# A change to a kernel

A Trainium2 kernel in raw Bass for eight cores. Each change is traced through the code before it is run; then its result is given, and at the end why.

## The inputs

From the reference program:

~~~python
kernel_name = 'mk_macaron_d1_jaxref_1024_7c04f3'
~~~

The reference program's inputs, by name, type and shape, before any split over the cores:

~~~text
L0_attn_x: float32 [16, 2048, 1024]
L0_attn_Wq: float32 [1024, 1024]
L0_attn_Wk: float32 [1024, 1024]
L0_attn_Wv: float32 [1024, 1024]
L0_attn_Wproj: float32 [1024, 1024]
L0_attn_lq1: float32 [64]
L0_attn_lk1: float32 [64]
L0_attn_lq2: float32 [64]
L0_attn_lk2: float32 [64]
L0_ffn_Wq: float32 [1024, 1024]
L0_ffn_bq: float32 [1024]
L0_ffn_Wk: float32 [1024, 1024]
L0_ffn_bk: float32 [1024]
L0_ffn_Wv: float32 [1024, 1024]
L0_ffn_bv: float32 [1024]
L0_ffn_Wr: float32 [1024, 16]
L0_ffn_br: float32 [16]
L0_ffn_Wo: float32 [256, 1024]
L0_ffn_bo: float32 [1024]
~~~

## The kernel

This version passes the check below. Parts that the changes do not touch are left out, as marked.

~~~python
import itertools
import math
import numpy as np
import ml_dtypes
import concourse.bass as bass
import concourse.mybir as mybir
from concourse.bass_utils import run_bass_kernel_spmd
F32 = mybir.dt.float32
BF16 = mybir.dt.bfloat16
U32 = mybir.dt.uint32
AF = mybir.ActivationFunctionType
ALU = mybir.AluOpType
AX = mybir.AxisListType
S = 2048
D = 1024
NT = 16
NC = 8
NB = 2
HD = 64
NH = 8
FK = 4
# ... lines 22 to 27 left out
def _rope_tables():
    dim = HD
    inv_freq = 1.0 / 10000.0 ** (np.arange(0, dim, 2, dtype=np.float32) / dim)
    t = np.arange(S, dtype=np.float32)
    freqs = np.outer(t, inv_freq)
    return np.cos(freqs).astype(np.float32), np.sin(freqs).astype(np.float32)
def _consts():
# ... lines 35 to 43 left out
    c["router"] = np.concatenate([
        (h[:, None] < h[None, :]).astype(np.float32), np.eye(16, dtype=np.float32),
        np.tile(np.arange(FK, dtype=np.float32)[None, :], (16, 1)), np.ones((16, 128), np.float32),
# ... lines 47 to 52 left out
        self.at = None
    def on(self, sem):
        self.count[sem.name] = self.count.get(sem.name, 0) + 1
        self.at = (sem, self.count[sem.name])
        return sem, 1
class Mem:
    def __init__(self, nc):
        self.x_io = nc.dram_tensor("x", [NB * S, D], F32, kind="ExternalInput").ap()
        self.y_io = nc.dram_tensor("y", [NB * S, D], F32, kind="ExternalOutput").ap()
# ... lines 62 to 73 left out
        self.qhat_d = nc.dram_tensor("qhat_d", [S, D], BF16, kind="Internal").ap()
        self.khat_d = nc.dram_tensor("khat_d", [S, D], BF16, kind="Internal").ap()
        self.vhat_d = nc.dram_tensor("vhat_d", [S, NH * 129], BF16, kind="Internal").ap()
        sbuf = lambda n, s, d: nc.alloc_sbuf_tensor(n, list(s), d).ap()
        self.x_res = sbuf("x_res", [128, NT * D], F32)
        self.reg_a = sbuf("reg_a", [128, NC * S], BF16)
# ... lines 80 to 82 left out
        self.vstrips = sbuf("vstrips", [128, 4160], BF16)
# ... lines 84 to 89 left out
        self.pt = sbuf("pt", [128, 2048], BF16)
        self.zstrip = sbuf("zstrip", [128, NT * 256], BF16)
# ... lines 92 to 105 left out
        ps = nc.alloc_psum_tensor("ps", [128, 4096], F32).ap()
        self.pb = [ps[:, i * 512:(i + 1) * 512] for i in range(8)]
        self.pwide = [ps[:, i * 1024:(i + 1) * 1024] for i in range(4)]
        self.psc = self.pwide[1:4]
# ... lines 110 to 115 left out
        self.ones16 = self.c32[:, 16:32]
        st = self.stats
        self.ln_mr, self.ln_lv, self.ln_r = (st[:, c0:c0 + 16] for c0 in (104, 120, 288))
# ... lines 119 to 122 left out
        vs = self.vstrips.bitcast(F32)
        self.acc = (self.scr2, vs[:, 0:1024])
# ... lines 125 to 129 left out
        (self.r_l1, self.r_l2, self.r_l, self.r_nmx, self.r_gt, self.r_eq, self.r_rank, self.r_sel, self.r_z, self.r_rz,
         self.r_ec, self.r_ds, self.r_ge, self.r_rg, self.r_gate, self.r_nws) = (col(488 + i) for i in range(16))
        self.r_hot, self.r_hotg = col(504, 4), col(508, 4)
        self.r_junk, self.r_junk2, self.r_diag, self.r_row = (col(512 + 16 * i, 16) for i in range(4))
        self.r_l1b, self.r_l12 = col(293), col(294)
        zf = self.zstrip.bitcast(F32)
        self.r_wrT = (self.scr[0:16, :], vs[0:16, 1024:2048])
        self.r_prod = zf[0:16, 0:1024]
        self.bo_row = (self.reg_a.bitcast(F32)[0:1, 4096:5120], self.big_b.bitcast(F32)[0:1, 0:1024])
# ... lines 139 to 146 stand in the diff
        self.ln_slots = (self.vprod2[:, 0:D], self.vprod[:, 0:D])
        self.ln_first_slots = [self.qk_strm[:, i * D:(i + 1) * D] for i in range(8)]
        scr12 = self.scr12.bitcast(BF16)
        self.p_ffn = ([scr12[:, i * 1024:(i + 1) * 1024] for i in range(4)] + [self.pt[:, 0:1024], self.pt[:, 1024:2048]],
                      [self.reg_a[:, i * 1024:(i + 1) * 1024] for i in range(6)])
        self.q_turned = [self.qk_strm[:, i * 1024:(i + 1) * 1024] for i in range(4)] + [
            self.wo[:, i * 1024:(i + 1) * 1024] for i in range(2)]
        self.mean_tmp = [self.wo.bitcast(F32)[:, i * 256:(i + 1) * 256] for i in range(2)]
        self.z_tiles = [self.zstrip[:, i * 1024:(i + 1) * 1024] for i in range(4)]
# ... lines 156 to 161 left out
        self.x_early = [ra[:, c0:c0 + D] for c0 in (3072, 5120, 6144, 7168)]
        a = nc.alloc_semaphore
        self.d_setup = a("d_setup")
        self.d_rope = a("d_rope")
        self.d_x = [a(f"d_x{i}") for i in range(NT)]
        self.d_early = [a(f"d_early{i}") for i in range(NT - EARLY_FROM)]
        self.d_y = [a(f"d_y{i}") for i in range(NT)]
        self.d_ln = [a(f"d_ln{i}") for i in range(2)]
        self.d_first = [a(f"d_first{i}") for i in range(8)]
# ... lines 171 to 177 stand in the diff
        self.d_qk = [a(f"d_qk{i}") for i in range(4)]
        self.d_v = [a(f"d_v{i}") for i in range(2)]
        self.d_qT = [a(f"d_qT{i}") for i in range(6)]
        self.d_vl = [a(f"d_vl{i}") for i in range(4)]
        self.d_zT = [a(f"d_zT{i}") for i in range(2)]
        self.d_wp = a("d_wp")
        self.dve = a("dve")
        self.act = a("act")
        self.pool = a("pool")
# ... lines 187 to 191 left out
        for n in ("diag", "row", "nmx", "soft", "hot", "idx", "rows", "ds", "ge", "sum", "hotg", "hotb", "cols", "gb",
# ... lines 193 to 196 left out
        self.fs, self.fe, self.fa, self.ff, self.fo, self.fr = a("fs"), a("fe"), a("fa"), a("ff"), a("fo"), a("fr")
# ... lines 198 to 205 left out
    def pair_weights(self, w, hp):
        c0 = (2 * w + hp) * S
        return self.reg_a[:, c0:c0 + 1024]
    def values(self, kt):
        return self.big_b[:, kt * V_COLS:kt * V_COLS + NH * 129]
    def ln2_turned(self, tt):
        if tt >= 9:
            return self.reg_a.rearrange("p (c t) -> p c t", c=NC)[:, :, tt * 128:(tt + 1) * 128]
        at = self.pt[:, (tt - 7) * 1024:(tt - 6) * 1024] if tt >= 7 else self.values(NT - 1 - tt)[:, 0:1024]
        return at.rearrange("p (c t) -> p c t", c=NC)
    def ln_input(self, L, i):
        tt = ln_tile(L, i)
        return self.x_early[tt - EARLY_FROM] if L == 3 and tt >= EARLY_FROM else self.x_tile(tt)
# ... lines 219 to 226 stand in the diff
    (NH - 1, p, side) for side in range(2) for p in range(NH)]
CORE_BLOCKS = [(i, kt) for i, (d, p, side) in enumerate(CORE_TILES) for kt in range(QT_PAIRS[d][side] + 1)]
CORE_GROUPS = len(CORE_BLOCKS) // GROUP
PAIR_GROUPS = CORE_GROUPS // NH
VALUE_LOADS = [(0, 0), (0, 3), (0, 7), (1, 12)]
QUARTERS = 4 * NT
OUT_LAG = 12
LAST = 16 * (NH - 1)
LAST_QUARTERS = dict(zip((0, 2, 4, 5, 6, 7, 8, 9, 10, 11, 12, 13), range(8 * (NH - 1) - OUT_LAG, QUARTERS - 8)))
MEANS_BESIDE = 12
LAST_PIECES = {s: [j] for j, s in enumerate((1, 3, 5, 7, 8, 11, 12, 13, 14), 8 * (NH - 3) - 5)}
# ... lines 238 to 245 left out
    d, p, side = CORE_TILES[i]
# ... lines 247 to 253 left out
    d, p, side = CORE_TILES[i]
# ... lines 255 to 258 left out
def tiles_from(n):
    return [i for i, kt in group_blocks(CORE_BLOCKS, n) if kt == 0] if n >= 0 else []
def group_blocks(blocks, n):
    return blocks[n * GROUP:(n + 1) * GROUP]
CORE_RING = [("scores", 0), ("scores", 1), ("scores", 2)]
for _n in range(0, CORE_GROUPS, 2):
    CORE_RING += [("scores", _m) for _m in (_n + 3, _n + 4) if _m < CORE_GROUPS]
    CORE_RING += [("out", quarter_before(_i)) for _m in (_n - 1, _n) for _i in tiles_from(_m)
                  if quarter_before(_i) is not None]
CORE_RING += [("out", quarter_before(_i)) for _i in tiles_from(CORE_GROUPS - 1) if quarter_before(_i) is not None]
LATE_QUARTERS = range(sum(kind == "out" for kind, _ in CORE_RING), QUARTERS)
CORE_RING += [("out", _e) for _e in LATE_QUARTERS]
CORE_AT = {e: i for i, e in enumerate(CORE_RING)}
# ... lines 272 to 279 stand in the diff
NEXT_ORDER = list(range(EARLY_FROM, NT)) + list(range(EARLY_FROM))
ONES = [(i, i + 1) for i in range(NT)]
TWOS = [(i, i + 2) for i in range(0, NT, 2)]
LN_GROUPS = [g for b in range(NB) for g in (TWOS[:7] + ONES[14:] if b else ONES, TWOS, TWOS[:7] + ONES[14:])]
def rstd_count(L, tt):
    return sum(len(g) for g in LN_GROUPS[:L]) + sum(lo <= tt for lo, hi in LN_GROUPS[L])
# ... lines 286 to 292 stand in the diff
    return k.ln_slots[i % 2] if L else k.ln_first_slots[i % 8]
def ln_landed(k, L, i):
    return (k.d_ln[i % 2], 16 * (8 * (L - 1) + i // 2 + 1)) if L else (k.d_first[i % 8], 16 * (i // 8 + 1))
def ln_tile(L, i):
    if L % 3 == 2:
        return QT_ORDER[i]
    return NEXT_ORDER[i] if L == 3 else i
def pe_program(t, k):
    for b in range(NB):
# ... lines 302 to 307 left out
def pe_means(t, k, R, lo, hi):
    L = 3 * (R // 2) + 2
    for o in range(lo, hi):
        t.wait_ge(k.s_rstd, rstd_count(L, o))
        rstd = k.ln_r[:, o:o + 1].broadcast_to([128, 16])
        for half in range(2):
            i = t.matmul(k.pb[half][0:16, 0:512], rstd, k.x_tile(QT_ORDER[o])[:, half * 512:(half + 1) * 512],
                         start=False, stop=(o == NT - 1))
            if o == NT - 1:
                i.then_inc((k.s_half, k.s_mean)[half], 1)
def pe_router(t, k, R):
    r = k.route
    small = k.pb[5]
    one16, one128 = k.r_one[:, 0:16], k.r_one
    if R == 0:
        for tt in range(NT):
            t.wait_ge(k.s_rstd, tt + 1)
            rstd = k.ln_r[:, tt:tt + 1].broadcast_to([128, 16])
            for half in range(2):
                i = t.matmul(k.pb[6 + half][0:16, 0:512], rstd, k.x_tile(tt)[:, half * 512:(half + 1) * 512],
                             start=(tt == 0), stop=(tt == NT - 1))
        i.then_inc(k.s_mean, 1)
    elif R % 2 == 0:
        t.wait_ge(k.s_acc, 16)
        for half in range(2):
            i = t.matmul(k.pb[6 + half][0:16, 0:512], k.ones16, k.acc[R % 2][:, half * 512:(half + 1) * 512],
                         start=True, stop=True)
        i.then_inc(k.s_mean, 1)
    t.wait_ge(k.s_mr, R + 1)
    t.matmul(small[0:16, 0:1], k.ones16, k.mr_col, start=True, stop=True).then_inc(k.s_mean, 1)
    t.matmul(small[0:16, 16:32], one16, k.r_diag, start=True, stop=True)._wait_ge(r["diag"], R + 1).then_inc(r["row"], 1)
    t.matmul(k.pb[4][:, 0:4], k.r_h128, k.r_hot, start=True, stop=True)._wait_ge(r["hot"], R + 1).then_inc(r["idx"], 1)
    t.matmul(small[0:16, 32:33], one16, k.r_ge, start=True, stop=True)._wait_ge(r["ge"], R + 1).then_inc(r["sum"], 1)
    cols = k.pb[6]
    for i in range(3):
        t.matmul(cols[:, 4 + 4 * i:8 + 4 * i], k.r_bias[i], k.r_hot, start=True, stop=True)
    t.matmul(cols[:, 0:4], one128, k.r_hotg, start=True, stop=True)._wait_ge(r["hotg"], R + 1).then_inc(r["cols"], 1)
LN2_RUNS = [[(0, 4)], [(4, 7), (7, 8)], [(8, 9), (9, 12)], [(12, 16)]]
def ln2_run(k, ch, lo, hi):
    if hi - lo == 1:
        return k.ln2_turned(lo)[:, ch, :]
    if lo >= 9:
        return k.reg_a[:, ch * S + lo * 128:ch * S + hi * 128]
    return k.big_b.rearrange("p (t c) -> p t c", t=NT)[:, NT - hi:NT - lo, ch * 128:(ch + 1) * 128][:, ::-1, :]
def pe_ffn_qkv(t, k, f, L):
    second = f % 2
    for u, (w, hp, qb) in enumerate(itertools.product(range(2), range(2), range(4))):
        if qb == 0:
            t.wait_ge(k.wpair, 4 * f + 2 * w + hp + 1)
        if w == 0 and hp == 0 and L:
# ... lines 358 to 364 left out
        if u == 4:
            t.wait_ge(k.d_wo, 16 * (f + 1))
            t.wait_ge(k.route["gbv"], f + 1)
            for half in range(2):
                for h in range(2):
                    i = t.matmul(k.pb[6 + half][0:1, 0:512], k.gbv[:, h:h + 1],
                                 k.wo[:, h * 1024 + half * 512:h * 1024 + (half + 1) * 512],
                                 start=(h == 0), stop=(h == 1))
            i.then_inc(k.route["crow"], 1)
        if u == 6:
            t.wait_ge(k.route["crow_ev"], f + 1)
            for half in range(2):
                i = t.matmul(k.pb[6 + half], k.ones_row_f32, k.bo_row[second][:, half * 512:(half + 1) * 512],
                             start=True, stop=True)
            i.then_inc(k.route["bias"], 1)
        for ch in range(NC):
            wp = k.pair_weights(w, hp)[:, ch * 128:(ch + 1) * 128]
            if second:
                for lo, hi in LN2_RUNS[qb]:
                    i = t.matmul(k.pb[u % 4][:, (lo - 4 * qb) * 128:(hi - 4 * qb) * 128], wp, ln2_run(k, ch, lo, hi),
                                 start=(ch == 0 and lo == 4 * qb), stop=(ch == NC - 1 and hi == 4 * qb + 4))
            else:
                i = t.matmul(k.pb[u % 4], wp, k.big_b[:, ch * S + qb * 512:ch * S + (qb + 1) * 512],
                             start=(ch == 0), stop=(ch == NC - 1))
# ... lines 389 to 392 left out
    for tt in range(NT):
# ... lines 394 to 397 left out
        for ch in range(NC):
            normed = k.ln2_turned(tt)[:, ch, :] if second else k.big_b[:, ch * S + tt * 128:ch * S + (tt + 1) * 128]
            i = t.matmul(k.pb[tt % 4][:, 0:256], normed,
                         wv[:, :, ch * 64:(ch + 1) * 64], start=(ch == 0), stop=(ch == NC - 1))
        i.then_inc(k.fv, 1)
    t.wait_ge(k.fv_ev, 16 * (f + 1))
    t.wait_ge(k.vinit, f + 1)
def ffn_released(t, k, f, at):
    if at < 2:
        return
    if at == 2:
        t.wait_ge(k.xb, 16 * (f + 1))
        return
    kind, n = FFN_RING[at - 3]
# ... lines 412 to 453 stand in the diff
        for m in (n + 3, n + 4):
            if m < FFN_GROUPS:
                scores(m)
# ... lines 457 to 471 stand in the diff
    for i in range(2):
        t.wait_ge(k.d_aw[i], 128 * (b + 1))
    t.wait_ge(k.wv, 8 * (b + 1))
    def project(tt, wb, bank):
        for fc in range(NC):
            for half in range(2):
                i = t.matmul(bank[:, half * 512:(half + 1) * 512], k.reg_a[:, fc * S + tt * 128:fc * S + (tt + 1) * 128],
                             wb[:, fc * D + half * 512:fc * D + (half + 1) * 512],
                             start=(fc == 0), stop=(fc == NC - 1))
        return i
    weights = (k.big_b[:, 0:NC * D], k.big_b[:, NC * D:2 * NC * D], k.wselg)
    for u in range(3 * NT):
        tt, w = u // 3, u % 3
        if w == 0:
            t.wait_ge(*ln_landed(k, L, tt))
# ... lines 487 to 494 stand in the diff
            t.wait_ge(k.fr, 16 * f + 16)
        if u >= 4:
            before, kind = (u - 4) // 3, (u - 4) % 3
            if kind == 2:
                t.wait_ge(k.av_ev, 16 * b + before + 1)
            else:
                t.wait_ge(k.ap_sq, 32 * b + 2 * before + kind + 1)
        project(tt, weights[w], k.pwide[u % 4]).then_inc(k.av if w == 2 else k.ap, 1)
# ... lines 503 to 519 left out
def pe_attn_core(t, k, b):
    n0 = CORE_GROUPS * b
    def scores(n):
        pw = core_buffer(k, "scores", n)
        core_released(t, k, b, CORE_AT["scores", n])
        for j, (m, kt) in enumerate(group_blocks(CORE_BLOCKS, n)):
            d, p, side = CORE_TILES[m]
            slot = q_slot(d, side)
            if kt == 0 and p == 0:
# ... lines 529 to 532 left out
            for hi in range(2):
                i = t.matmul(pw[:, hi * 512 + j * 128:hi * 512 + (j + 1) * 128],
                             k.reg_a[hi * 64:(hi + 1) * 64, p * S + kt * 128:p * S + (kt + 1) * 128],
                             k.q_turned[slot][hi * 64:(hi + 1) * 64, p * 128:(p + 1) * 128],
                             start=True, stop=True, tile_position=(hi * 64, 0))
        i.then_inc(k.cs, 1)
    def attend(n):
        t.wait_ge(k.ce, n0 + n + 1)
        for j, (m, kt) in enumerate(group_blocks(CORE_BLOCKS, n)):
            d, p, side = CORE_TILES[m]
            last = kt == QT_PAIRS[d][side]
            if kt == 0:
# ... lines 545 to 549 left out
            if p == 0 and side == 0 and (d, kt) in VALUE_LOADS:
                t.wait_ge(k.d_vl[VALUE_LOADS.index((d, kt))], 16 * (b + 1))
            if last:
                t.wait_ge(k.cm, 128 * b + m + 1)
            for hi in range(2):
                c0 = hi * 512 + j * 128
                i = t.matmul(k.pb[m % 2][:, hi * 129:(hi + 1) * 129], k.p_core[n % 6][:, c0:c0 + 128],
                             k.values(kt)[:, p * 129:(p + 1) * 129],
                             start=(kt == 0 and hi == 0), stop=(last and hi == 1))
# ... lines 559 to 570 left out
    for e in LATE_QUARTERS:
        if e == QUARTERS - 4:
            t.wait_ge(k.cf, 128 * (b + 1))
            t.wait_ge(k.s_beside, 4 * MEANS_BESIDE * (b + 1))
            for half in range(2):
                t.matmul(k.pb[half][0:16, 0:512], k.ones16, k.acc[1][:, half * 512:(half + 1) * 512],
# ... lines 577 to 581 left out
def act_setup(s, k):
    w, cst = k.wts, k.cst
    for dst, src in [
        (k.tri_bf, cst["tri_bf"][:, :]), (k.sm[:, 0:292], cst["router"][:, :]), (k.pcol, cst["pcol"][:, :]),
        (k.r_br, w["ffn_br"][:, :]),
        (k.r_bias[0].rearrange("p (a d) -> p a d", a=2), w["ffn_bq"][:, None, :].broadcast_to([16, 2, FDH])),
        (k.r_bias[1].rearrange("p (a d) -> p a d", a=2), w["ffn_bk"][:, None, :].broadcast_to([16, 2, FDH])),
        (k.r_bias[2].rearrange("p (a d) -> p a d", a=2), w["ffn_bv"][:, None, :].broadcast_to([16, 2, FDH])),
        (k.rows[:, 0:64], w["lq1"][None, :].broadcast_to([128, 64])),
        (k.rows[:, 64:128], w["lk1"][None, :].broadcast_to([128, 64])),
        (k.rows[:, 128:192], w["lq2"][None, :].broadcast_to([128, 64])),
        (k.rows[:, 192:256], w["lk2"][None, :].broadcast_to([128, 64])),
# ... lines 594 to 597 left out
def act_program(s, k):
    c = Order()
    act_setup(s, k)
    for b in range(NB):
# ... lines 602 to 618 left out
def act_rstd_log(s, k, c, L, group):
    lo, hi = group
    s.activation(out=k.ln_lv[:, lo:hi], in_=k.ln_var[:, lo:hi], func=AF.Ln, bias=k.lneps_col)._wait_ge(
        k.s_var, 16 * L + hi).then_inc(*c.on(k.s_log))
def act_rstd_exp(s, k, c, L, group):
    lo, hi = group
    s.activation(out=k.ln_r[:, lo:hi], in_=k.ln_lv[:, lo:hi], func=AF.Exp, scale=-0.5)._wait_ge(
# ... lines 626 to 635 left out
def act_ffn_weights(s, k, c, f):
    for w, hp in itertools.product(range(2), range(2)):
        c0 = (4 * w + 2 * hp) * 512
        s.copy(k.pair_weights(w, hp).rearrange("p (c s d) -> p s c d", c=NC, s=2),
               k.wsel[:, c0:c0 + 1024].rearrange("p (s c d) -> p s c d", s=2, c=NC))._wait_ge(
                   k.d_sel[2 * w + hp], 32 * (f + 1)).then_inc(*c.on(k.wpair))
def act_ffn_values(s, k, c, f):
    for tt in range(NT):
        s.copy(k.vstrips.rearrange("p (h t c) -> p h t c", h=FK, t=NT)[:, :, tt, 0:64],
               k.pb[tt % 4][:, 0:256].rearrange("p (h c) -> p h c", h=FK))._wait_ge(
                   k.fv, 16 * f + tt + 1).then_inc(*c.on(k.fv_ev))
def act_ffn_attn(s, k, c, f):
# ... lines 648 to 654 stand in the diff
            k.fs, FFN_GROUPS * f + n + 1).then_inc(*c.on(k.fe))
        if n in log_at:
            act_rstd_log(s, k, c, L, log_at[n])
        if n - 2 in log_at:
            act_rstd_exp(s, k, c, L, log_at[n - 2])
    for n in sorted(log_at):
        if n >= FFN_GROUPS:
            act_rstd(s, k, c, L, log_at[n])
    for lo, hi in groups:
        if hi - lo == 1 and (lo, hi) not in log_at.values():
            act_rstd(s, k, c, L, (lo, hi))
def qkv_f32(k, tt, w):
    c0 = (tt % 2) * 2048 + w * 1024
    return k.qk_strm.bitcast(F32)[:, c0:c0 + 1024]
def act_attn_qkv(s, k, c, b):
    sq = (k.scr, k.scr2)
    for tt in range(NT):
        for w in range(2):
            n = 32 * b + 2 * tt + w
            pw = k.pwide[(3 * tt + w) % 4]
            if n >= 4:
                s.wait_ge(k.ap_norm, n - 3)
            s.copy(qkv_f32(k, tt, w), pw)._wait_ge(k.ap, n + 1).then_inc(*c.on(k.ap_copy))
            if n >= 2:
                s.wait_ge(k.ap_ms, n - 1)
            s.activation(out=sq[w][:, 0:D], in_=pw, func=AF.Square).then_inc(*c.on(k.ap_sq))
# ... lines 681 to 689 left out
        s.copy(k.v_rows[tt % 2].rearrange("p (h c) -> p h c", h=NH)[:, :, 0:128],
               k.pwide[(3 * tt + 2) % 4].rearrange("p (h c) -> p h c", h=NH))._wait_ge(k.av, n + 1).then_inc(*c.on(k.av_ev))
# ... lines 692 to 701 left out
def act_attn_core(s, k, c, b):
    st = k.stats
    L = 3 * b + 2
    def rstd(d, side):
        cols = lambda a: moments_of(a, d, side)
        if 8 * b + d:
            s.wait_ge(k.c_norm, 2 * (8 * b + d))
        s.activation(out=cols(st[:, 136:152]), in_=cols(k.zmom[:, 208:224]), func=AF.Ln, bias=k.lneps_col,
                     scale=1.0 / 128)._wait_ge(k.cz_var, moments_count(b, d, side)).then_inc(*c.on(k.act))
        s.activation(out=cols(st[:, 224:240]), in_=cols(st[:, 136:152]), func=AF.Exp, scale=-0.5,
# ... lines 712 to 717 left out
        d, at = n // PAIR_GROUPS, n % PAIR_GROUPS
# ... lines 719 to 730 left out
def dve_program(v, k):
    c = Order()
    dve_setup(v, k, c)
    for b in range(NB):
# ... lines 735 to 745 left out
def dve_setup(v, k, c):
    for ap, val in [
        (k.ones_row_f32, 1.0), (k.ones16, 1.0), (k.lneps_col, LN_EPS), (k.rmseps_col, RMS_EPS),
# ... lines 749 to 751 left out
def dve_lambda(v, k, c):
    R = k.rows
# ... lines 754 to 758 left out
    v.tensor_scalar(k.neglam_col, R[:, 260:261], LAMBDA_INIT, -1.0, ALU.add, ALU.mult)._wait_ge(
# ... lines 760 to 770 left out
def dve_ln_apply(v, k, c, L, tt):
# ... lines 772 to 777 left out
    v.tensor_scalar(ln_slot(k, L, tt), k.ln_input(L, tt), k.ln_mu[:, one], k.ln_r[:, one],
                    ALU.subtract, ALU.mult)._wait_ge(k.s_rstd, rstd_count(L, tt)).then_inc(*c.on(k.s_out))
def dve_mean(v, k, c, R, tt):
    x, r, acc = k.ln_input(3 * (R // 2), tt), k.ln_r[:, tt:tt + 1], k.acc[R % 2]
    if tt == 0:
        v.tensor_scalar(acc, x, r, None, ALU.mult).then_inc(k.s_acc, 1)
    else:
        v.wait_ge(k.s_acc, tt)
        v.scalar_tensor_tensor(acc, x, r, acc, ALU.mult, ALU.add).then_inc(k.s_acc, 1)
def dve_router(v, k, c, R):
    r = k.route
    small = k.pb[5]
    wrT = k.r_wrT[R % 2]
    L = 3 * (R // 2) + 2 * (R % 2)
    v.wait_ge(k.s_rstd, rstd_count(L, NT - 1))
    if R == 0:
        v.wait_ge(k.d_setup, SETUP_LOADS * 16)
        v.reduce_sum(k.r_l12, wrT, axis=AX.X)._wait_ge(k.d_wr, 16).then_inc(*c.on(k.dve))
        v.tensor_scalar(k.r_nws, k.r_l12, -1.0 / S, None, ALU.mult)._wait_ge(*c.at).then_inc(*c.on(k.dve))
    v.scalar_tensor_tensor(k.ln_mr, k.ln_r, 1.0, k.ln_mu, ALU.mult, ALU.mult, accum_out=k.mr_col).then_inc(*c.on(k.s_mr))
    v.wait_ge(k.d_wr, 16 * (R + 1))
    if R:
        v.wait_ge(r["gb"], R)
    mean = k.pwide[0 if R % 2 else 3]
    if R % 2:
        v.wait_ge(k.s_half, R // 2 + 1)
    else:
        v.wait_ge(k.s_mean, 2 * R + 1)
    v.scalar_tensor_tensor(k.r_prod[:, 0:512], mean[0:16, 0:512], 1.0 / S, wrT[:, 0:512], ALU.mult, ALU.mult,
                           accum_out=k.r_l1).then_inc(*c.on(k.dve))
    v.wait_ge(k.s_mean, 2 * R + 1)
    v.scalar_tensor_tensor(k.r_prod[:, 512:1024], mean[0:16, 512:1024], 1.0 / S, wrT[:, 512:1024], ALU.mult, ALU.mult,
                           accum_out=k.r_l1b).then_inc(*c.on(k.dve))
    prods = c.at
    v.wait_ge(k.s_mean, 2 * R + 2)
    v.scalar_tensor_tensor(k.r_l2, k.pb[5][0:16, 0:1], k.r_nws, k.r_br, ALU.mult, ALU.add).then_inc(*c.on(k.dve))
    v.tensor_add(k.r_l12, k.r_l1, k.r_l1b)._wait_ge(*prods).then_inc(*c.on(k.dve))
    v.tensor_add(k.r_l, k.r_l12, k.r_l2)._wait_ge(*c.at).then_inc(*c.on(k.dve))
    v.tensor_scalar(k.r_diag, k.r_id, k.r_l, None, ALU.mult)._wait_ge(*c.at).then_inc(*c.on(r["diag"]))
# ... lines 817 to 819 left out
    v.scalar_tensor_tensor(k.r_junk2, row, k.r_l, k.r_one[:, 0:16], ALU.is_gt, ALU.mult,
                           accum_out=k.r_gt).then_inc(*c.on(k.dve))
    v.scalar_tensor_tensor(k.r_diag, row, k.r_l, k.r_lt, ALU.is_equal, ALU.mult, accum_out=k.r_eq).then_inc(*c.on(k.dve))
    v.tensor_add(k.r_rank, k.r_gt, k.r_eq)._wait_ge(*c.at).then_inc(*c.on(k.dve))
    v.tensor_scalar(k.r_hot, k.r_ranks, k.r_rank, None, ALU.is_equal)._wait_ge(*c.at).then_inc(*c.on(r["hot"]))
    v.tensor_scalar(k.r_sel, k.r_rank, float(FK), None, ALU.is_lt).then_inc(*c.on(k.dve))
    v.reciprocal(k.r_rz, k.r_z)._wait_ge(r["soft"], R + 1).then_inc(*c.on(k.dve))
    v.wait_ge(*c.at)
    v.scalar_tensor_tensor(k.r_ds, k.r_ec, k.r_rz, k.r_sel, ALU.mult, ALU.mult).then_inc(*c.on(r["ds"]))
    v.tensor_scalar(k.sel_rows, k.pb[4][:, 0:4], k.pcol, None, ALU.add)._wait_ge(r["idx"], R + 1).then_inc(*c.on(r["rows"]))
# ... lines 830 to 832 left out
    v.tensor_scalar(k.r_hotg, k.r_hot, k.r_gate, None, ALU.mult).then_inc(*c.on(r["hotg"]))
    v.wait_ge(r["cols"], R + 1)
    v.tensor_copy(k.gate_row, k.pb[6][:, 0:4]).then_inc(*c.on(k.dve))
    for s in range(2):
        part = slice(64 * s, 64 * s + 64)
        picked = k.pb[6][part, 0:16].rearrange("p (a h s) -> p a h s", h=2, s=2)[:, :, :, s]
        v.tensor_copy(k.cols8[part].rearrange("p (a h) -> p a h", h=2), picked).then_inc(*c.on(r["gb"] if s else k.dve))
    v.tensor_mul(k.gbv, k.bias_col[:, 4:6], k.gate_col)._wait_ge(*c.at).then_inc(*c.on(r["gbv"]))
def dve_ffn_qkv(v, k, c, f):
    def add_bias(i):
# ... lines 843 to 846 left out
        v.scalar_tensor_tensor(k.x_tile(i), k.pwide[3], 0.5, k.x_tile(i), ALU.mult, ALU.add).then_inc(*c.on(k.xb))
    v.memset(k.vstrips.rearrange("p (a c) -> p a c", c=65)[:, :, 64:65], 1.0).then_inc(*c.on(k.vinit))
    for u, (w, hp, qb) in enumerate(itertools.product(range(2), range(2), range(4))):
        v.tensor_scalar((k.qsel, k.ksel)[w][:, hp * S + qb * 512:hp * S + (qb + 1) * 512], k.pb[u % 4],
                        k.bias_col[:, 2 * w + hp:2 * w + hp + 1], k.gate_col[:, hp:hp + 1],
                        ALU.add, ALU.mult)._wait_ge(k.fq, 16 * f + u + 1).then_inc(*c.on(k.fq_ev))
        if u == 3:
            v.wait_ge(k.d_bo, 16 * (f + 1))
            v.tensor_tensor(k.bo_row[f % 2], k.pwide[3][0:1, :], k.bo_row[f % 2], ALU.add)._wait_ge(
# ... lines 856 to 858 left out
    for i in range(9, NT):
        add_bias(i)
    if f == 0:
        dve_lambda(v, k, c)
def dve_ffn_attn(v, k, c, f):
    b, ci = f // 2, f % 2
    def fixup(i):
        m = 16 * f + i
# ... lines 867 to 878 stand in the diff
            k.fo, 16 * f + i + 1).then_inc(*c.on(k.fr))
    def norm_after(i):
        L = 3 * b + 1
        v.wait_ge(k.fr, 16 * f + i + 1)
        dve_ln_stats(v, k, c, L, i)
        if i >= 2:
            dve_ln_apply(v, k, c, L, i - 2)
    def stats_next_batch(j):
        tt = NEXT_ORDER[j]
        if tt >= EARLY_FROM:
            v.wait_ge(k.d_early[tt - EARLY_FROM], 16)
        else:
            v.wait_ge(k.d_x[tt], 16 * (b + 2))
        dve_ln_stats(v, k, c, 3 * b + 3, j)
    def norm_next_batch(j):
        dve_ln_apply(v, k, c, 3 * b + 3, j)
        dve_mean(v, k, c, 2 * b + 2, j)
    def centre_values(ch):
        strip = k.wv_strip.rearrange("p (h d) -> p h d", h=NH)
        v.reduce_sum(k.wv_mean, strip, axis=AX.X)._wait_ge(k.d_wv, 16 * (8 * b + ch + 1)).then_inc(*c.on(k.dve))
        v.tensor_scalar(k.wv_mean, k.wv_mean, -1.0 / 128, None, ALU.mult)._wait_ge(*c.at).then_inc(*c.on(k.dve))
        v.tensor_tensor(k.wselg[:, ch * D:(ch + 1) * D].rearrange("p (h d) -> p h d", h=NH), strip,
                        k.wv_mean[:, :, None].broadcast_to([128, NH, 128]), ALU.add)._wait_ge(*c.at).then_inc(*c.on(k.wv))
# ... lines 902 to 926 stand in the diff
    dve_ffn_qkv(v, k, c, f)
    dve_ffn_attn(v, k, c, f)
def dve_attn_qkv(v, k, c, b):
    st = k.stats
    v.wait_ge(k.d_rope, 32)
    temps = [k.vstrips[:, i * 1024:(i + 1) * 1024] for i in range(4)] + [k.pt[:, 0:1024], k.pt[:, 1024:2048]]
    heads = lambda a: a.rearrange("p (h d) -> p h d", d=64)
    halves = lambda a: a.rearrange("p (h e d) -> p h e d", e=2, d=32)
    wide = [128, 16, 2, 32]
    for tt in range(NT):
# ... lines 937 to 946 left out
        for w in range(2):
            v.tensor_tensor(heads(temps[w]), heads(qkv_f32(k, tt, w)),
                            k.qkrstd[:, 16 * w:16 * w + 16][:, :, None].broadcast_to([128, 16, 64]),
                            ALU.mult)._wait_ge(k.ap_copy, n + w + 1).then_inc(*c.on(k.ap_norm))
# ... lines 951 to 957 left out
        cosb = k.cosb_bf[:, tt * 32:(tt + 1) * 32][:, None, None, :].broadcast_to(wide)
        sinb = k.sinb_bf[:, tt * 32:(tt + 1) * 32][:, None, None, :].broadcast_to(wide)
        for w in range(2):
            v.tensor_tensor(halves(temps[2 + w]), halves(temps[w]), cosb, ALU.mult)._wait_ge(
                k.ap_norm, n + w + 1).then_inc(*c.on(k.ap_cos))
            v.tensor_tensor(halves(temps[4 + w]), halves(temps[w])[:, :, ::-1, :], sinb, ALU.mult).then_inc(*c.on(k.ap_sin))
        for w in range(2):
# ... lines 965 to 968 left out
            out = halves(k.zstrip[:, slot * 1024:(slot + 1) * 1024])
# ... lines 970 to 973 left out
def dve_attn_core(v, k, c, b):
    st, zm = k.stats, k.zmom
    L, R = 3 * b + 2, 2 * b + 1
    def z_head(i):
        d, p, side = CORE_TILES[i]
        return k.z_tiles[2 * (d % 2) + side][:, p * 128:(p + 1) * 128]
    def fixup(i):
        m = 128 * b + i
        d, p, side = CORE_TILES[i]
        ob, rd, o2 = k.pb[i % 2], k.zst[:, 2 * (i % 2):2 * (i % 2) + 2], k.zst[:, 4 + 128 * (i % 2):132 + 128 * (i % 2)]
        v.reciprocal(rd, ob[:, 0:258].rearrange("p (a c) -> p a c", c=129)[:, :, 128:129])._wait_ge(
# ... lines 985 to 987 left out
        v.tensor_scalar(o2, ob[:, 129:257], rd[:, 1:2], k.neglam_col, ALU.mult, ALU.mult)._wait_ge(k.c_rec, m + 1).then_inc(*c.on(k.c_t1))
# ... lines 989 to 993 left out
        v.scalar_tensor_tensor(z_head(i), ob[:, 0:128], rd[:, 0:1], o2, ALU.mult, ALU.add)._wait_ge(
            k.c_t1, m + 1).then_inc(*c.on(k.cf))
    def statistics(i):
        d, p, side = CORE_TILES[i]
        m0 = 96 * (d % 2) + 6 * (2 * p + side)
        v.bn_stats(zm[:, m0:m0 + 6], z_head(i))._wait_ge(k.cf, 128 * b + i + 1).then_inc(*c.on(k.c_bn))
    def moments(d, side):
# ... lines 1001 to 1010 left out
        v.tensor_tensor(sq, dif, dif, ALU.mult)._wait_ge(*c.at).then_inc(*c.on(k.dve))
        v.scalar_tensor_tensor(var, sq, 32.0, var, ALU.mult, ALU.add)._wait_ge(*c.at).then_inc(*c.on(k.cz_var))
    def normalise(d, side):
# ... lines 1014 to 1016 left out
        v.tensor_tensor(z, z, rs[:, :, None].broadcast_to([128, NH, 128]), ALU.mult).then_inc(*c.on(k.c_norm))
# ... lines 1018 to 1062 left out
    for i, (d, p, side) in enumerate(CORE_TILES):
        if d == NH - 1:
            between_last(i - LAST)
        elif side == 0:
# ... lines 1067 to 1083 left out
def pool_program(g, k):
    c = Order()
    xv = k.x_io.rearrange("(b t p) f -> b t p f", b=NB, p=128)
    for tt in range(NT):
# ... lines 1088 to 1092 left out
    for b in range(NB):
# ... lines 1094 to 1096 left out
        if b + 1 < NB:
            pool_early(g, k, b)
        pool_exchange(g, k, b)
def pool_exchange(g, k, b):
    yv = k.y_io.rearrange("(b t p) f -> b t p f", b=NB, p=128)
    xv = k.x_io.rearrange("(b t p) f -> b t p f", b=NB, p=128)
    for tt in range(NT):
        g.dma_start(out=yv[b, tt], in_=k.x_tile(tt))._wait_ge(
            k.fr, 16 * (2 * b + 1) + tt + 1).then_inc(k.d_y[tt], 16)
        if b + 1 < NB and tt < EARLY_FROM:
            g.wait_ge(k.d_y[tt], 16 * (b + 1))
            g.dma_start(out=k.x_tile(tt), in_=xv[b + 1, tt]).then_inc(k.d_x[tt], 16)
def pool_early(g, k, b):
    xv = k.x_io.rearrange("(b t p) f -> b t p f", b=NB, p=128)
    g.wait_ge(k.fv, 16 * (2 * b + 2))
    for tt in range(EARLY_FROM, NT):
        g.dma_start(out=k.x_early[tt - EARLY_FROM], in_=xv[b + 1, tt]).then_inc(k.d_early[tt - EARLY_FROM], 16)
def pool_late(g, k, b):
    xv = k.x_io.rearrange("(b t p) f -> b t p f", b=NB, p=128)
    for tt in range(EARLY_FROM, NT):
# ... lines 1117 to 1121 left out
def pool_ffn(g, k, b, ci):
    f = 2 * b + ci
    w = k.wts
    slot = [k.big_b[:, i * NC * D:(i + 1) * NC * D] for i in range(2)]
    def load_wo():
        if f:
            g.wait_ge(k.fo, 16 * f)
        if ci:
# ... lines 1130 to 1135 left out
    for i, name in enumerate(("ffn_wq", "ffn_wk", "ffn_wv")):
        if f == 2 and i == 2:
            load_wo()
        for h in range(FK):
            g.indirect_dma_start(out=k.wsel[:, (4 * i + h) * 512:(4 * i + h + 1) * 512], out_offset=None, in_=w[name][:, :],
                                 in_offset=bass.IndirectOffsetOnAxis(ap=k.sel_rows[:, h:h + 1], axis=0)).then_inc(
                                     k.d_sel[2 * i + h // 2], 16)
    if ci == 0 and b:
        pool_late(g, k, b)
    if ci == 0:
        strips = [(c, name) for c in range(NC) for name in ("attn_wqT", "attn_wkT", "attn_wvT")]
# ... lines 1147 to 1153 stand in the diff
            else:
                if ch:
                    g.wait_ge(k.wv, 8 * b + ch)
                g.dma_start(out=k.wv_strip, in_=src).then_inc(k.d_wv, 16)
def pool_mean(g, k, c, b, j):
    o, quarter = j // 4, j % 4
    n = 4 * MEANS_BESIDE * b + j
    cols = slice(quarter * 256, (quarter + 1) * 256)
    x, r, acc = k.x_tile(QT_ORDER[o])[:, cols], k.ln_r[:, o:o + 1], k.acc[1][:, cols]
    g.wait_ge(k.s_rstd, rstd_count(3 * b + 2, o))
    if o == 0:
        if quarter == 0:
            g.wait_ge(k.ap_rope, 32 * (b + 1))
        g.tensor_scalar(acc, x, r, None, ALU.mult).then_inc(k.s_beside, 1)
    else:
        tmp = k.mean_tmp[j % 2]
        g.wait_ge(k.s_beside, n - 1)
        g.tensor_scalar(tmp, x, r, None, ALU.mult).then_inc(*c.on(k.pool))
        g.tensor_tensor(acc, acc, tmp, ALU.add)._wait_ge(*c.at).then_inc(k.s_beside, 1)
def pool_attn(g, k, c, b):
    vt = k.vhat_d.rearrange("(t p) c -> p t c", p=128)
    def load_values(i, lo, hi):
        for j in range(2):
            g.wait_ge(k.d_v[j], 16 * (8 * b + (hi + 1 - j) // 2))
        g.dma_start(out=k.big_b.rearrange("p (t c) -> p t c", c=V_COLS)[:, lo:hi, 0:NH * 129], in_=vt[:, lo:hi, :]).then_inc(
# ... lines 1179 to 1184 left out
    for n in range(CORE_GROUPS):
# ... lines 1186 to 1189 left out
        for j, (i, kt) in enumerate(group_blocks(CORE_BLOCKS, n)):
            d, p, side = CORE_TILES[i]
            if kt == QT_PAIRS[d][side]:
                pt = k.p_core[n % 6].rearrange("p (a q) -> p a q", a=2)[:, :, j * 128:(j + 1) * 128]
                g.tensor_tensor(pt, pt, k.tri_bf[:, None, :].broadcast_to([128, 2, 128]), ALU.mult)._wait_ge(
# ... lines 1195 to 1197 left out
def sp_program(q, k):
    for tt in range(NT):
        turn_normed(q, k, 0, tt)
    for b in range(NB):
# ... lines 1202 to 1204 left out
        if b + 1 < NB:
            load_router_weights(q, k, 0)
        sp_ffn_second(q, k, b)
    for tt in range(NT):
        q.wait_ge(k.d_y[tt], 16 * NB)
def load_router_weights(q, k, second):
    q.dma_start(out=k.r_wrT[second], in_=k.wts["ffn_wrT"][:, :]).then_inc(k.d_wr, 16)
def load_ffn_bias(q, k, second):
    q.dma_start(out=k.bo_row[second], in_=k.wts["ffn_bo"][None, :]).then_inc(k.d_bo, 16)
def turn_normed(q, k, L, tt):
    if L % 3 == 2:
        out = k.ln2_turned(ln_tile(L, tt))
    else:
        strips = (k.reg_a if L % 3 == 1 else k.big_b[:, 0:NC * S]).rearrange("p (c t) -> p c t", c=NC)
        out = strips[:, :, tt * 128:(tt + 1) * 128]
# ... lines 1220 to 1245 stand in the diff
        q.wait_ge(k.d_qk[2 * (qt % 2)], 16 * (8 * b + qt // 2 + 1))
        q.dma_start_transpose(k.q_turned[slot].rearrange("p (c t) -> p c t", c=NC),
                              k.qhat_d[qt * 128:(qt + 1) * 128, :]).then_inc(k.d_qT[slot], 16)
    def turn_z(d, side):
        if d:
            q.wait_ge(k.ao, QUARTERS * b + 4 * (2 * d - 2 + side) + 4)
        elif b:
            q.wait_ge(k.ao, QUARTERS * b)
        q.dma_start_transpose(k.z_turned[side].rearrange("p (c t) -> p c t", c=NC),
                              k.z_tiles[2 * (d % 2) + side])._wait_ge(
                                  k.c_norm, 2 * (8 * b + d) + side + 1).then_inc(k.d_zT[side], 16)
    for tt in range(NT):
        slot = (2 * tt) % 4
        q.dma_start(out=k.qhat_d.rearrange("(t p) f -> t p f", p=128)[tt],
                    in_=k.zstrip[:, slot * 1024:(slot + 1) * 1024])._wait_ge(
                        k.ap_rope, 32 * b + 2 * tt + 1).then_inc(k.d_qk[slot], 16)
        q.wait_ge(k.av, 16 * b + tt + 1)
        q.dma_start_transpose(k.reg_a.rearrange("p (c t) -> p c t", c=NC)[:, :, tt * 128:(tt + 1) * 128],
                              k.zstrip[:, (slot + 1) * 1024:(slot + 2) * 1024])._wait_ge(
# ... lines 1265 to 1267 left out
        if tt == 11:
            q.wait_ge(k.fo, 16 * (2 * b + 1))
# ... lines 1270 to 1275 left out
    for d in range(1, NH + 1):
# ... lines 1277 to 1280 left out
        turn_z(d - 1, 0)
        turn_z(d - 1, 1)
        if d >= 2:
            for o in (2 * d - 4, 2 * d - 3):
                turn_normed(q, k, 3 * b + 2, o)
    for o in (NT - 2, NT - 1):
        turn_normed(q, k, 3 * b + 2, o)
# ... lines 1288 to 1310 left out
def make_inputs(inputs, core):
    x = np.ascontiguousarray(np.asarray(inputs["L0_attn_x"])[2 * core:2 * core + 2].reshape(NB * S, D))
# ... lines 1313 to 1336 left out
def kernel(**inputs):
# ... lines 1338 to 1342 left out
    out = np.stack([r["y"].reshape(NB, S, D) for r in res.results])
    return out.reshape(16, S, D).astype(np.float32)
~~~

## The check

Each version is built for the chip and then run in the instruction-level simulator with its race detector on. The run must end, and the outputs must be finite and agree with the reference within bounds. A version can fail by a data race, a semaphore race, a deadlock, NaN or inf, wrong values, a read of memory that it has not written, or a refusal by the build. The simulator fills memory that was never written with NaN and refuses most reads of bytes that still belong to an earlier tile. The race detector takes semaphore waits and drains, with what follows from them, as order. Queue order serves between TensorE's matmuls and transposes, except in the row-tile case below; on another engine it does not order a compute instruction's write after an earlier compute instruction's read, whatever the distance. It also counts as data races, when nothing orders them, two engines on one PSUM bank and 32-partition quadrant, reads included; two matmuls from different row tiles of one tiling mode into one bank and quadrant; and two Pool instructions in which different Q7 cores both read or both write the same 16 partitions, the cores being counted from each operand's start partition. A wait on an engine's compute instruction covers its earlier compute instructions. Most reads of SBUF or PSUM bytes last written under another tensor's name are refused, padding included.

## Change 1, to the kernel above

~~~diff
--- before.py
+++ after.py
@@ -139,8 +139,9 @@
         self.cols8, self.gate_row = self.rowbuf[:, 0:8], self.rowbuf[:, 8:12]
         self.gate_col, self.bias_col = self.cols8[:, 0:2], self.cols8[:, 2:8]
         self.wsel = self.wselg[:, 0:6144]
-        self.z_ring = [self.zstrip[:, i * 256:(i + 1) * 256] for i in range(3)]
-        self.zt_ring = [self.zstrip[:, 768 + i * 256:1024 + i * 256] for i in range(3)]
+        self.z_ring = [self.zstrip[:, i * 256:(i + 1) * 256] for i in range(4)]
+        self.z_pairs = [self.zstrip[:, i * 512:(i + 1) * 512] for i in range(2)]
+        self.zt_ring = [self.zstrip[:, 1024 + i * 256:1280 + i * 256] for i in range(4)]
         self.qsel = self.qk_strm[:, 0:4096]
         self.ksel = self.qk_strm[:, 4096:8192]
         self.v_rows = (self.vprod, self.vprod2)
@@ -171,7 +172,7 @@
         self.d_wr = a("d_wr")
         self.d_bo = a("d_bo")
         self.d_sel = [a(f"d_sel{i}") for i in range(6)]
-        self.d_zf = [a(f"d_zf{i}") for i in range(3)]
+        self.d_zf = [a(f"d_zf{i}") for i in range(4)]
         self.d_wo = a("d_wo")
         self.d_aw = [a(f"d_aw{i}") for i in range(2)]
         self.d_wv = a("d_wv")
@@ -219,8 +220,10 @@
     def x_tile(self, tt):
         return self.x_res[:, tt * D:(tt + 1) * D]
 GROUP = 4
-FFN_BLOCKS = [(hp, qt, kt) for qt in range(NT) for hp in range(2) for kt in range(NT)]
-FFN_GROUPS = len(FFN_BLOCKS) // GROUP
+FFN_UNITS = [(two, hp) for two in range(NT // 2) for hp in range(2)]
+UNIT_GROUPS = NT // 2
+FFN_GROUPS = len(FFN_UNITS) * UNIT_GROUPS
+FFN_OUT_LAG = 22
 QT_PAIRS = [(7, 8)] + [(15 - i, i) for i in range(7)]
 QT_ORDER = [qt for two in QT_PAIRS for qt in two]
 CORE_TILES = [(d, p, side) for d in range(NH - 1) for p in range(NH) for side in range(2)] + [
@@ -272,8 +275,8 @@
 FFN_RING = [("scores", 0), ("scores", 1), ("scores", 2)]
 for _n in range(0, FFN_GROUPS, 2):
     FFN_RING += [("scores", _m) for _m in (_n + 3, _n + 4) if _m < FFN_GROUPS]
-    if _n % 8 == 2 and _n > 16:
-        FFN_RING.append(("out", _n // 8 - 2))
+    if _n % 8 == FFN_OUT_LAG % 8 and _n >= FFN_OUT_LAG:
+        FFN_RING.append(("out", (_n - FFN_OUT_LAG) // 8))
 FFN_RING += [("out", NT - 2), ("out", NT - 1)]
 FFN_AT = {e: i for i, e in enumerate(FFN_RING)}
 EARLY_FROM = 12
@@ -286,7 +289,7 @@
 def ffn_buffer(k, kind, n):
     return k.psc[FFN_AT[kind, n] % 3]
 def z_uses(f, i):
-    return (6, 5, 5)[i % 3] * f + i // 3 + 1
+    return 4 * f + i // 4 + 1
 def core_buffer(k, kind, n):
     return k.psc[CORE_AT[kind, n] % 3]
 def ln_slot(k, L, i):
@@ -412,42 +415,41 @@
     t.wait_ge(*((k.fe, FFN_GROUPS * f + n + 1) if kind == "scores" else (k.fr, 16 * f + n + 1)))
 def pe_ffn_out(t, k, f, i):
     ffn_released(t, k, f, FFN_AT["out", i])
-    t.wait_ge(k.d_zf[i % 3], 16 * z_uses(f, i))
+    t.wait_ge(k.d_zf[i % 4], 16 * z_uses(f, i))
     ob = ffn_buffer(k, "out", i)
     for half in range(2):
         cols = slice(half * 512, (half + 1) * 512)
         for ch in range(2):
-            m = t.matmul(ob[:, cols], k.zt_ring[i % 3][:, ch * 128:(ch + 1) * 128],
+            m = t.matmul(ob[:, cols], k.zt_ring[i % 4][:, ch * 128:(ch + 1) * 128],
                          k.wo[:, ch * 1024 + half * 512:ch * 1024 + (half + 1) * 512], start=(ch == 0), stop=(ch == 1))
     m.then_inc(k.fo, 1)
 def pe_ffn_attn(t, k, f):
     n0 = FFN_GROUPS * f
     def scores(n):
-        blocks = group_blocks(FFN_BLOCKS, n)
+        (two, hp), kt0 = FFN_UNITS[n // UNIT_GROUPS], 2 * (n % UNIT_GROUPS)
         pw = ffn_buffer(k, "scores", n)
         ffn_released(t, k, f, FFN_AT["scores", n])
-        for j, hi in itertools.product(range(GROUP), range(2)):
-            hp, qt, kt = blocks[j]
-            i = t.matmul(pw[:, hi * 512 + j * 128:hi * 512 + (j + 1) * 128],
-                         k.ksel[hi * 64:(hi + 1) * 64, hp * S + kt * 128:hp * S + (kt + 1) * 128],
-                         k.qsel[hi * 64:(hi + 1) * 64, hp * S + qt * 128:hp * S + (qt + 1) * 128],
+        for j, hi in itertools.product(range(2), range(2)):
+            i = t.matmul(pw[:, hi * 512 + j * 256:hi * 512 + (j + 1) * 256],
+                         k.ksel[hi * 64:(hi + 1) * 64, hp * S + (kt0 + j) * 128:hp * S + (kt0 + j + 1) * 128],
+                         k.qsel[hi * 64:(hi + 1) * 64, hp * S + two * 256:hp * S + (two + 1) * 256],
                          start=True, stop=True, tile_position=(hi * 64, 0))
         i.then_inc(k.fs, 1)
     def attend(n):
         t.wait_ge(k.fe, n0 + n + 1)
         pt = k.p_ffn[f % 2][n % 6]
-        for j, (hp, qt, kt) in enumerate(group_blocks(FFN_BLOCKS, n)):
-            m = 16 * f + qt
-            if kt == 0 and hp == 0 and m >= 2:
-                t.wait_ge(k.ff, m - 1)
-            for hi in range(2):
-                c0 = hi * 512 + j * 128
-                h = 2 * hp + hi
-                i = t.matmul(k.pb[qt % 2][:, h * 65:(h + 1) * 65], pt[:, c0:c0 + 128],
-                             k.vstrips[:, h * 1040 + kt * 65:h * 1040 + (kt + 1) * 65],
-                             start=(kt == 0 and h == 0), stop=(kt == NT - 1 and h == FK - 1))
-            if kt == NT - 1 and hp == 1:
-                i.then_inc(k.fa, 1)
+        u, kt0 = n // UNIT_GROUPS, 2 * (n % UNIT_GROUPS)
+        hp, m = FFN_UNITS[u][1], 16 * f + u
+        if kt0 == 0 and m >= 2:
+            t.wait_ge(k.ff, m - 1)
+        for j, side, hi in itertools.product(range(2), range(2), range(2)):
+            kt, h = kt0 + j, 2 * hp + hi
+            c0 = hi * 512 + j * 256 + side * 128
+            i = t.matmul(k.pb[u % 2][:, (2 * side + hi) * 65:(2 * side + hi + 1) * 65], pt[:, c0:c0 + 128],
+                         k.vstrips[:, h * 1040 + kt * 65:h * 1040 + (kt + 1) * 65],
+                         start=(kt == 0 and side == 0 and hi == 0), stop=(kt == NT - 1 and side == 1 and hi == 1))
+        if kt == NT - 1:
+            i.then_inc(k.fa, 1)
     for n in range(3):
         scores(n)
     for n in range(0, FFN_GROUPS, 2):
@@ -457,15 +459,15 @@
         for m in (n - 1, n):
             if m >= 0:
                 attend(m)
-        if n % 8 == 2 and n > 16:
-            pe_ffn_out(t, k, f, n // 8 - 2)
+        if n % 8 == FFN_OUT_LAG % 8 and n >= FFN_OUT_LAG:
+            pe_ffn_out(t, k, f, (n - FFN_OUT_LAG) // 8)
     attend(FFN_GROUPS - 1)
-    pe_ffn_out(t, k, f, NT - 2)
 def pe_ffn(t, k, b, ci):
     f = 2 * b + ci
     pe_ffn_qkv(t, k, f, 3 * b + 2 * ci)
     pe_ffn_attn(t, k, f)
     if ci:
+        pe_ffn_out(t, k, f, NT - 2)
         pe_ffn_out(t, k, f, NT - 1)
 def pe_attn_qkv(t, k, b):
     f, L = 2 * b, 3 * b + 1
@@ -487,8 +489,9 @@
         if u == 0:
             t.wait_ge(k.ff, 16 * (f + 1))
         elif u == 1:
+            pe_ffn_out(t, k, f, NT - 2)
             pe_ffn_out(t, k, f, NT - 1)
-            t.wait_ge(k.fe, FFN_GROUPS * (f + 1))
+            t.wait_ge(k.fr, 16 * f + 14)
         elif u == 2:
             t.wait_ge(k.fr, 16 * f + 15)
         elif u == 3:
@@ -648,7 +651,7 @@
     b, ci = f // 2, f % 2
     L = 3 * b + 1 + 2 * ci
     groups = LN_GROUPS[L] if L < 3 * NB else []
-    first = 8 * 1 + 4 if ci else 8 * 3 + 2
+    first = 8 * 2 + 2 if ci else 8 * 4
     log_at = {8 * (hi - 1) + first: (lo, hi) for lo, hi in groups if hi < NT and (ci or hi - lo == 2)}
     for n in range(FFN_GROUPS):
         s.activation(out=k.p_ffn[ci][n % 6], in_=ffn_buffer(k, "scores", n), func=AF.Exp, scale=0.125)._wait_ge(
@@ -867,12 +870,18 @@
         ob = k.pb[i % 2][:, 0:260].rearrange("p (a c) -> p a c", c=65)
         rd = k.stats[:, 160 + 8 * (i % 2):168 + 8 * (i % 2)]
         v.reciprocal(rd[:, 0:4], ob[:, :, 64:65])._wait_ge(k.fa, m + 1).then_inc(*c.on(k.dve))
-        v.tensor_mul(rd[:, 4:8], rd[:, 0:4], k.gate_row)._wait_ge(*c.at).then_inc(*c.on(k.dve))
-        if z_uses(f, i) > 1:
-            v.wait_ge(k.d_zf[i % 3], 16 * (z_uses(f, i) - 1))
-        v.tensor_tensor(k.z_ring[i % 3].rearrange("p (a d) -> p a d", d=64), ob[:, :, 0:64],
-                        rd[:, 4:8][:, :, None].broadcast_to([128, 4, 64]), ALU.mult)._wait_ge(
-                            *c.at).then_inc(*c.on(k.ff))
+        two, hp = FFN_UNITS[i]
+        v.tensor_tensor(rd[:, 4:8].rearrange("p (t h) -> p t h", t=2), rd[:, 0:4].rearrange("p (t h) -> p t h", t=2),
+                        k.gate_row[:, None, 2 * hp:2 * hp + 2].broadcast_to([128, 2, 2]), ALU.mult)._wait_ge(
+                            *c.at).then_inc(*c.on(k.dve))
+        gated = c.at
+        if hp == 0 and z_uses(f, 2 * two) > 1:
+            for tt in (2 * two, 2 * two + 1):
+                v.wait_ge(k.d_zf[tt % 4], 16 * (z_uses(f, tt) - 1))
+        out = k.z_pairs[two % 2].rearrange("p (t e) -> p t e", t=2)[:, :, hp * 128:(hp + 1) * 128]
+        v.tensor_tensor(out.rearrange("p t (h d) -> p t h d", d=64), ob[:, :, 0:64].rearrange("p (t h) d -> p t h d", t=2),
+                        rd[:, 4:8].rearrange("p (t h) -> p t h", t=2)[:, :, :, None].broadcast_to([128, 2, 2, 64]),
+                        ALU.mult)._wait_ge(*gated).then_inc(*c.on(k.ff))
     def add_output(i):
         x = k.x_tile(i)
         v.scalar_tensor_tensor(x, ffn_buffer(k, "out", i), 0.5, x, ALU.mult, ALU.add)._wait_ge(
@@ -902,25 +911,23 @@
     centre_at = {(3 * ch + 2) // 2 + 1: ch for ch in range(NC)} if ci == 0 else {}
     for i in range(NT):
         fixup(i)
-        if i >= 1:
-            add_output(i - 1)
-        if ci == 0 and i >= 1:
-            norm_after(i - 1)
+        if i >= 2:
+            add_output(i - 2)
+        if ci == 0 and i >= 2:
+            norm_after(i - 2)
         if i in centre_at:
             centre_values(centre_at[i])
         if ci and b + 1 < NB:
             if i >= 2:
                 norm_next_batch(i - 2)
-            for j in ([0, 1] if i == 0 else [i + 1]):
-                if j < NT:
-                    stats_next_batch(j)
-    if ci and b + 1 < NB:
-        norm_next_batch(NT - 2)
-    add_output(NT - 1)
-    if ci == 0:
-        norm_after(NT - 1)
-    elif b + 1 < NB:
-        norm_next_batch(NT - 1)
+            for j in ([0, 1], [2], [3], [])[i] if i < 4 else [i]:
+                stats_next_batch(j)
+    for i in (NT - 2, NT - 1):
+        if ci and b + 1 < NB:
+            norm_next_batch(i)
+        add_output(i)
+        if ci == 0:
+            norm_after(i)
 def dve_ffn(v, k, c, b, ci):
     f = 2 * b + ci
     dve_router(v, k, c, f)
@@ -1147,7 +1154,7 @@
         g.wait_ge(k.fv, 16 * (f + 1))
         for i, (ch, name) in enumerate(strips):
             if i % 2 == 0 and i:
-                g.wait_ge(k.d_zf[(i // 2 - 1) % 3], 16 * z_uses(f, i // 2 - 1))
+                g.wait_ge(k.ff, 16 * f + i // 2)
             src = w[name][ch * 128:(ch + 1) * 128, :]
             if i % 3 < 2:
                 g.dma_start(out=slot[i % 3][:, ch * D:(ch + 1) * D], in_=src).then_inc(k.d_aw[i % 3], 16)
@@ -1220,26 +1227,29 @@
     q.dma_start_transpose(out, ln_slot(k, L, tt))._wait_ge(
         k.s_out, 16 * L + tt + 1).then_inc(ln_landed(k, L, tt)[0], 16)
 def turn_z(q, k, f, i):
-    if i >= 3:
-        q.wait_ge(k.fo, 16 * f + i - 2)
-    q.dma_start_transpose(k.zt_ring[i % 3].rearrange("p (c t) -> p c t", c=2), k.z_ring[i % 3])._wait_ge(
-        k.ff, 16 * f + i + 1).then_inc(k.d_zf[i % 3], 16)
+    if i >= 4:
+        q.wait_ge(k.fo, 16 * f + i - 3)
+    q.dma_start_transpose(k.zt_ring[i % 4].rearrange("p (c t) -> p c t", c=2), k.z_ring[i % 4])._wait_ge(
+        k.ff, 16 * f + 2 * (i // 2) + 2).then_inc(k.d_zf[i % 4], 16)
 def sp_ffn_first(q, k, b):
-    for i in range(NT):
+    for i in range(0, NT, 2):
         turn_z(q, k, 2 * b, i)
-        if i >= 3:
-            turn_normed(q, k, 3 * b + 1, i - 3)
+        turn_z(q, k, 2 * b, i + 1)
+        for tt in (i - 3, i - 2):
+            if tt >= 0:
+                turn_normed(q, k, 3 * b + 1, tt)
     for tt in range(NT - 3, NT):
         turn_normed(q, k, 3 * b + 1, tt)
 def sp_ffn_second(q, k, b):
-    for i in range(NT):
+    for i in range(0, NT, 2):
         turn_z(q, k, 2 * b + 1, i)
-        if b + 1 < NB and i >= 3:
-            turn_normed(q, k, 3 * b + 3, i - 3)
+        turn_z(q, k, 2 * b + 1, i + 1)
+        for tt in (i - 1, i):
+            if b + 1 < NB and tt >= 0:
+                turn_normed(q, k, 3 * b + 3, tt)
     if b + 1 < NB:
         load_ffn_bias(q, k, 0)
-        for tt in range(NT - 3, NT):
-            turn_normed(q, k, 3 * b + 3, tt)
+        turn_normed(q, k, 3 * b + 3, NT - 1)
 def sp_attn(q, k, b):
     def turn_queries(d, side):
         slot, qt = q_slot(d, side), QT_PAIRS[d][side]
~~~

### Trace

1. Hunks in order, without judgement.
 - `z_ring` grows from 3 to 4 slots (zstrip columns 0..1023). `z_pairs` views the same bytes as two 512-wide slots. `zt_ring` becomes 4 slots at columns 1024..2047.
 - `d_zf` becomes 4 semaphores.
 - `FFN_BLOCKS` becomes `FFN_UNITS`, pairs of query tiles per head pair; `FFN_OUT_LAG = 22`.
 - `FFN_RING` gets its outs at other places, and `z_uses` changes to a ring of four.
 - `pe_ffn_out`, `scores` and `attend` use the new indices. Out 14 moves out of `pe_ffn_attn` into `pe_ffn` (ci=1) or into `u == 1` of the attention projections (ci=0), whose wait turns from `fe` into `fr` 14.
 - ACT's `first` becomes 18 or 32.
 - DVE `fixup` works on pairs. `add_output` and `norm_after` lag by 2. The statistics schedule changes, and the tail becomes a loop.
 - Pool paces its strips on `ff`. SP's `turn_z` and `turn_normed` orders change.

2. Ring arithmetic. FFN_GROUPS = 16 units * 8 = 128, as before. Outs fall at n = 22, 30, ..., 126, giving (n-22)//8 = 0..13, then 14 and 15 are appended. The PE loop issues `scores(n+3)`, `scores(n+4)`, attends, then the out, in ring order. Length is 128+16 = 144, ending: 139 = scores 126, 140 = scores 127, 141 = out 13, 142 = out 14, 143 = out 15. Banks follow `psc[at % 3]`: out 13 in pwide[1], out 14 in pwide[2], out 15 in pwide[3], which is banks 6 and 7.

3. Do the attention projections still wait for the right user? u=1 writes pwide[1], last held by out 13, and waits for `fr` 14. u=2 writes pwide[2] and waits for `fr` 15. The u=3 line `t.wait_ge(k.fr, 16 * f + 16)` covers pwide[3]. Out 14 needs `FFN_RING[139]`, so `fe` 127; out 15 needs `fe` 128. All four handovers hold.

4. Scores and attend. For n=0: unit (0,0), kt0=0; each matmul writes 256 columns at hi*512 + j*256, bank hi of the pair, so the two row tiles use different banks. Attend reads pt at hi*512 + j*256 + side*128, which matches. Output columns are (2*side+hi)*65 in `pb[u % 2]`, 260 in total. Only the first matmul of a unit has start, which by the Trainium skill's PSUM page clears the bank's bits, so the other three column ranges overwrite first. `t.wait_ge(k.ff, m - 1)` protects the bank from the fixup two units back. Layout agrees with the [two sides x two heads] view in `fixup`.

5. `fixup`. The gate multiply takes `gate_row[:, None, 2*hp:2*hp+2]` broadcast to [128,2,2], ordered by `c.at` on the reciprocal. The final multiply waits on `gated`, saved before the `d_zf` waits. For hp=0 both tiles' earlier transposes are awaited: two=2 means tiles 4 and 5, z_uses = 2, wait 16 on `d_zf[0]` and `d_zf[1]`. The hp=1 half follows that wait. `turn_z` i=4 waits `ff` 6, which is both halves, and `fo` 2... recheck in the next step.

6. Correction to that number: i=4 gives `16 * f + i - 3` = 1, meaning out 0 done, the previous reader of zt slot 0. i=15 gives 12, out 11 done, slot 3. These are right. In f=1, SP reaches `turn_z` 0 only after attention, which follows all of f=0's outs.

7. Is there a cycle? Middle trip, f=1, i=4: SP does turn_z 4 and 5, then turn_normed 3 and 4, the last needing `norm_next_batch(4)` in DVE trip 6. Trip 6 does fixup 6 (its `d_zf` wait is for tiles 2 and 3, already turned), then add_output 4, whose out 4 runs at n=54 and needs turn_z 4 and the `fe` of scores 56. Fixup 6 needs attend 55, in loop n=56. No loop forms. Statistics: trip 4 takes j=4, tile 0, whose reload needs `fr` 1, from trip 2. Trip 15 takes tile 11, added in trip 13. ACT: tile t's log sits at 8t+18 and its statistics in trip t, which needs attend 8t+7. For ci=0, log at 8t+32 follows trip t+2 (attend 8t+23). These close.

8. Pool strips: `ff` waits reach 11 for strips 22 and 23; `centre_values(7)` runs in trip 12. The destinations big_b are freed by the `fv` wait before the loop. Fine.

9. zstrip neighbours. `r_prod` covers bf16 columns 0..2047 of 16 rows, now all of zt_ring. In f=2's router DVE waits `s_mean` 2R+1 first, which PE raises after out 15's reads. The attention rope's slots 0 and 1 come after DVE's add_output(15), which waited `fo` 16. Closed.

10. The tail of `dve_ffn_attn`, ci=1, b=0. Old order: norm_next_batch(14), `add_output(NT - 1)`, then norm_next_batch(15). New order inside `for i in (NT - 2, NT - 1)`: norm_next_batch(14), add_output(14), norm_next_batch(15), add_output(15). The question is who relied on add_output(15) preceding the last mean. `norm_next_batch(15)` ends with `dve_mean(..., R=2, 15)`, which raises `s_acc` to 16. PE's router for R=2 begins `t.wait_ge(k.s_acc, 16)` and then writes `k.pb[6 + half][0:16, 0:512]` with start=True: banks 6 and 7, partitions 0..15.

11. Banks 6 and 7 hold out 15 (step 2), read by add_output(15): `ffn_buffer(k, "out", i)`, all 128 partitions. In the old order a wait for `s_acc` 16 covered that earlier DVE instruction. In the new order the read comes after the increment. Does anything else hold PE? In `pe_ffn` the last call is out 15, whose only releases are `fe` 128 and `d_zf`. `pe_router` for R=2 has no wait on `fr`; `s_mr` comes after these matmuls. The lines 302-307 of `pe_program` are left out, and no `fr` wait is printed between the two calls. Nor does dve_mean(15) depend on add_output(15): it reads tile 11, the rstd and acc.

12. So once `s_acc` reaches 16 and the out-15 matmuls are issued, PE may overwrite rows 0..15 of banks 6 and 7 while DVE is about to read them, or is reading them. The PSUM page calls a TensorE write beside a VectorE read of one bank and quadrant a collision. The data could also be wrong for x tile 15, but the missing order comes first. The f=0 case is harmless, since u=3 waits `fr` 16.

13. Weighing. Ring, pairs, transposes and pacing hold up. The one fault is the router's mean matmuls of the second batch against add_output(15) in pwide[3], unordered on every schedule as far as the printed lines show. The forecast is a data race on PSUM banks 6 and 7; wrong values would only follow from it.

Verdict before the run: it fails with a data race (chance of passing: 7 in 100).

### Result

The version failed with a data race.

~~~text
PsumBankConflict: PSUM bank conflict (core 0): PE WRITE(ps) and the earlier DVE READ(ps) both use PSUM bank 6, partitions 0-31, and nothing orders them: the earlier instruction is DVE instruction #1375 and engine PE is only synchronized with DVE instructions through #1374.
Prior Instruction I-25838 : DVE TensorScalarPtr wait:S[fo]>=32 out=[dt.float32@x_res_set+15360:[[16384, 128], [1, 1024]]] in=[dt.float32@ps_set+3072:[[4096, 128], [1, 1024]], 0.5, dt.float32@x_res_set+15360:[[16384, 128], [1, 1024]]] op0=AluOpType.mult reverse0=False op1=AluOpType.add reverse1=False apply_transpose=False is_tensor_scalar_addr=False is_scalar_tensor_tensor=True is_tensor_tensor_scan=False negate_second_output=False  update:S[fr]++1
Current Instruction I-11215 :  PE Matmult out=[dt.float32@ps_set+3072:[[4096, 16], [1, 512]]] in=[dt.float32@scr12_set+1024:[[2048, 128], [1, 512]], dt.float32@c32_set+16:[[32, 128], [1, 16]]] start_tensor_calc=True stop_tensor_calc=True tile_size=(128, 32) tile_position=(0, 0) 
  Fil
~~~

## Trying a fix

Steps 10 to 12 found this fault. PE's Matmult is the R=2 mean matmul into bank 6; DVE #1375, waiting `fo` 32, is `add_output(15)`; #1374 carries the last `s_acc` increment. The reordered tail took that cover away, so PE must wait for `fr` 32.

~~~diff
--- before.py
+++ after.py
@@ -333,4 +333,5 @@
     elif R % 2 == 0:
         t.wait_ge(k.s_acc, 16)
+        t.wait_ge(k.fr, 16 * R)
         for half in range(2):
             i = t.matmul(k.pb[6 + half][0:16, 0:512], k.ones16, k.acc[R % 2][:, half * 512:(half + 1) * 512],
~~~

For R=2 the new wait asks for `fr` 32, which `add_output(15)` of f=1 raises, so both halves of pwide[3] are read before PE writes them. That DVE instruction needs only `fo` 32 from an earlier PE matmul, so no cycle forms. Later `fr` increments belong to f=2 and f=3 and follow the wait. The remaining risk is a second fault in the batch handover or the new SP order that this race hid. Chance of passing: 86 in 100.

The patched version passed the check.

The patched version passed, though it was not run on a chip. The pass confirms that a wait for `fr` 32 supplies the missing order, and the check reported no second fault behind it. The patch cures the fault and keeps every line of the change. It orders the R=2 mean matmuls after `add_output(15)`, as the old order on DVE did. Calling `add_output(15)` before `norm_next_batch(15)` in the tail is another place to mend.

## Why change 1 failed

Before the change, `add_output(NT - 1)` stood ahead of the last mean on DVE, so PE's wait for `s_acc` 16 covered that read as well. `s_mr` is awaited only after the mean matmuls and could not replace it.

The deciding rules are the check's (a wait on an engine's compute instruction covers its earlier compute instructions, not its later ones) and the Trainium skill's PSUM page: TensorE writing while VectorE reads one bank and quadrant raises `PSUM_COLLISION` and can return wrong data. A chip would be exposed to that; not run.

The trace in hindsight. The forecast was right, and steps 10 and 11 decided it.

Step 5 is false at "and `fo` 2": `16 * f + i - 3` gives 1 for i=4, which step 6 put right. Step 7 is false at "its statistics in trip t": `([0, 1], [2], [3], [])[i]` takes j = 1, 2 and 3 in trips 0, 1 and 2, which is earlier and harmless. The same step's "8t+18" and "8t+32" hold only for the last tile of a group: `log_at` uses `hi - 1`, and most groups there are pairs, so the first tile of a pair has its log 8 groups later, with its partner's; this is harmless too.

Step 11 leaned on left-out lines 302-307; the message settles that no wait there orders the pair. Step 6's claim that attention comes first for f=1 also rests on unprinted lines. No second fault was named, and the patched version passed without showing one.

To carry over. When a change moves a PSUM read past an instruction whose increment another engine awaits, check which earlier instructions that wait used to cover, and whether the engine's next write goes to the bank still to be read.
